# A change to a kernel

A Trainium2 kernel in raw Bass for eight cores. Each change is traced through the code before it is run; then its result is given, and at the end why.

## The inputs

From the reference program:

~~~python
kernel_name = 'mk_recurrent_d1_jaxref_1024_c9a68d'
def setup_inputs(seed: int = 0):
    np.random.seed(seed)
    _w = jnp.asarray
    def _L0_attn_setup():
        import jax, jax.numpy as jnp
        import numpy as np
        B, L, E, H, G, W, D = (2, 4096, 1024, 16, 2, 256, 64)
        def _rope(q, k, sin, cos):
            qe, qo = (q[..., ::2], q[..., 1::2])
            ke, ko = (k[..., ::2], k[..., 1::2])
            q_rot = jnp.concatenate([qe * cos - qo * sin, qe * sin + qo * cos], axis=-1)
            k_rot = jnp.concatenate([ke * cos - ko * sin, ke * sin + ko * cos], axis=-1)
            return (q_rot, k_rot)
        key = jax.random.key(seed)
        ks = jax.random.split(key, 8)
        kv_dim = E // (H // G)
        s = 0.02
        return {'x': jax.random.normal(ks[0], (B, L, E), jnp.float32), 'Wq1': jax.random.normal(ks[1], (E, E), jnp.float32) * s, 'Wq2': jax.random.normal(ks[2], (E, E), jnp.float32) * s, 'Wk1': jax.random.normal(ks[3], (E, kv_dim), jnp.float32) * s, 'Wk2': jax.random.normal(ks[4], (E, kv_dim), jnp.float32) * s, 'Wv': jax.random.normal(ks[5], (E, kv_dim), jnp.float32) * s, 'Wout': jax.random.normal(ks[6], (E, E), jnp.float32) * s, 'bout': jnp.zeros((E,), jnp.float32), 'lq1': jnp.full((D,), 0.1, jnp.float32), 'lk1': jnp.full((D,), 0.1, jnp.float32), 'lq2': jnp.full((D,), -0.1, jnp.float32), 'lk2': jnp.full((D,), -0.1, jnp.float32)}
    _L0_attn_in = _L0_attn_setup()
    def _L0_ffn_setup():
        import jax, jax.numpy as jnp
        import numpy as np
        DIM = 1024
        HIDDEN = 3072
        SCALE = 1.0 / 127.0
        def _dequant(w_int, dtype):
            return w_int.astype(dtype) * jnp.asarray(SCALE, dtype)
        key = jax.random.key(seed)
        k_x, k_g, k_u, k_d = jax.random.split(key, 4)
        x = jax.random.normal(k_x, (4, 2048, DIM), dtype=jnp.float32)
        w_gate = jax.random.randint(k_g, (HIDDEN, DIM), -127, 128, dtype=jnp.int32)
        w_up = jax.random.randint(k_u, (HIDDEN, DIM), -127, 128, dtype=jnp.int32)
        w_down = jax.random.randint(k_d, (DIM, HIDDEN), -127, 128, dtype=jnp.int32)
        return {'x': x, 'w_gate': w_gate, 'w_up': w_up, 'w_down': w_down}
    _L0_ffn_in = _L0_ffn_setup()
    _d = {
        "L0_attn_x": _L0_attn_in["x"],
        "L0_attn_Wq1": _L0_attn_in["Wq1"],
        "L0_attn_Wq2": _L0_attn_in["Wq2"],
        "L0_attn_Wk1": _L0_attn_in["Wk1"],
        "L0_attn_Wk2": _L0_attn_in["Wk2"],
        "L0_attn_Wv": _L0_attn_in["Wv"],
        "L0_attn_Wout": _L0_attn_in["Wout"],
        "L0_attn_bout": _L0_attn_in["bout"],
        "L0_attn_lq1": _L0_attn_in["lq1"],
        "L0_attn_lk1": _L0_attn_in["lk1"],
        "L0_attn_lq2": _L0_attn_in["lq2"],
        "L0_attn_lk2": _L0_attn_in["lk2"],
        "L0_ffn_w_gate": _L0_ffn_in["w_gate"],
        "L0_ffn_w_up": _L0_ffn_in["w_up"],
        "L0_ffn_w_down": _L0_ffn_in["w_down"],
    }
    _x0 = _d["L0_attn_x"]
    _d["L0_attn_x"] = jax.random.normal(jax.random.fold_in(jax.random.key(seed), 1), (2, 16384, 1024), dtype=_x0.dtype)
    del _x0
    return _d
~~~

## The kernel

This version passes the check below. Parts that the changes do not touch are left out, as marked.

~~~python
import numpy as np
from contextlib import ExitStack
import concourse.bass as bass
import concourse.mybir as mybir
from concourse.bass_utils import run_bass_kernel_spmd
F32 = mybir.dt.float32
BF16 = mybir.dt.bfloat16
I32 = mybir.dt.int32
AF = mybir.ActivationFunctionType
ALU = mybir.AluOpType
AX = mybir.AxisListType
B, L, E, H, G, W, D = 2, 16384, 1024, 16, 2, 256, 64
HID = 3072
NCORE = 8
QPC = 4096
NW = 16
AW = 2176
ACH = AW // 128
EPS = 1e-5
HALF127 = 0.5 / 127.0
CY = 0.25 / 127.0 ** 3
BLK = [(0, 512), (512, 512), (1024, 512), (1536, 512), (2048, 128)]
XSLOT = [0, 1, 2, 0, 1]
PBS = ([(0, j) for j in range(6)] + [(1, j) for j in range(6)]
# ... lines 25 to 27 left out
NPB = len(PBS)
PB_OF = {bj: i for i, bj in enumerate(PBS)}
V_AFTER = {14: 0, 17: 1, 26: 2, 35: 3, 37: 4}
T_BEFORE = {2: 4, 3: 5, 4: 6, 5: 7, 10: 8, 12: 9, 14: 10, 16: 11, 19: 12, 21: 13, 23: 14, 25: 15, 26: 16,
            28: 17, 30: 18, 32: 19, 34: 20, 36: 21, 38: 22, 40: 23, 42: 24}
T_OF = {ch: i for i, ch in T_BEFORE.items()}
ST_AFTER = {0: 5, 1: 6, 2: 7}
ST_AFTER.update({T_OF[ch] - 4: ch for ch in range(8, 25)})
TAB_AT = {3: 2, 16: 3, 19: 4}
CAST_AT = {34: 0, 37: 1, 40: 2, 43: 3}
WDC_AT = {12: 0, 17: 1, 22: 2, 27: 3, 32: 4}
WDC_BEAT = {40: 5, 52: 6, 64: 7}
WO_BEAT = 24
Q_AT = {22 + 2 * n: divmod(n, 4) for n in range(8)}
# ... lines 42 to 44 left out
    for ch in range(4):
# ... lines 46 to 55 left out
AUX, NAUX = _aux_numbers()
def _store_counts():
    tot, out = [0, 0, 0, 0], []
    for i, (b, j) in enumerate(PBS):
        tot[i % 4] += 16 * (8 if j == 8 else 1)
        out.append(tot[i % 4])
    return out, tot
EO_AFTER, EO_ALL = _store_counts()
def _x_slots():
    seen, slots, nth = [0, 0, 0, 0], [], []
    for ch in range(17 + 32):
        s = ch % 4 if ch < NP1 else (ch - NP1) % 2
        seen[s] += 1
        slots.append(s)
        nth.append(seen[s])
    return slots, nth
XS, XN = _x_slots()
BEATS = []
for _g in range(4):
    for _m in range(24):
        for _h in range(2):
            BEATS += [("G", _g, _m, _h), ("U", _g, _m, _h)]
    for _h in range(2):
        for _i in range(8):
            _m = _i if _h == 0 else 7 - _i
            BEATS += [("D0", _g, _m, _h), ("D1", _g, _m, _h), ("D2", _g, _m, _h), ("O", _g, _m, _h)]
NB = len(BEATS)
NU = 256
NQD = NU // 4
RL, RA, RT = 3, 6, 7
LV = lambda q: {14: 13, 15: 11, 31: 13}.get(q, 16)
def ub(u):
    if u < 64:
        return (15 * u) // 8
    return 121 + (49 * (u - u % 2 - 64)) // 20 + 2 * (u % 2)
U_AT = {}
for _u in range(NU):
    U_AT.setdefault(ub(_u), []).append(_u)
SCORES_AT = {}
for _u in range(NU):
    SCORES_AT.setdefault(ub(_u - 1) if _u >= 64 and _u % 2 else ub(_u), []).append(_u)
V_AT = {}
for _q in range(NQD):
    _b = ub(4 * _q + 3) + LV(_q)
    V_AT.setdefault(next((x for x in (_b, _b - 1, _b - 2) if x in SCORES_AT), _b), []).append(_q)
def _tenants():
    ffn, ring, by_beat, by_quad = 0, [], {}, {}
    for b in range(NB + 20):
        for q in V_AT.get(b, []):
            by_quad[q] = len(ring)
            ring.append(("a", q + 1))
        if b < NB and BEATS[b][0] in ("G", "U", "D0", "O"):
            by_beat[b] = (len(ring), ffn)
            ring.append(("d", ffn + 1))
            ffn += 1
    return ring, by_beat, by_quad, ffn
RING, RB, RQ, NFF = _tenants()
TH_OF, _n = {}, 0
# ... lines 114 to 117 left out
TH_B = sorted(TH_OF)
O_B = [b for b in range(NB) if BEATS[b][0] == "O"]
O_OF = {b: i for i, b in enumerate(O_B)}
GB = lambda i: 160 * (i // 24) + 4 * (i % 24)
CASTS = lambda i: i < 48
STORED = lambda i: 24 <= i < 48
def _gate_up_loads():
    slots = [(0, 1, 2, 5, 3, 4)[i % 6] if i < 18 else i % 3 for i in range(96)]
    nth = [sum(1 for j in range(i + 1) if slots[j] == s and CASTS(j) == CASTS(i)) for i, s in enumerate(slots)]
    prev = [max([j for j in range(i) if slots[j] == s], default=-1) for i, s in enumerate(slots)]
    return slots, nth, prev
WS, WN, WPREV = _gate_up_loads()
LATE_CAST = {}
# ... lines 131 to 134 left out
FFN_OF = lambda b: RB[b][1]
# ... lines 136 to 146 left out
        uses.append((s, sum(1 for x in loads if x[1] == s)))
    return loads, uses
WD_LOADS, WD_USES = _down_loads()
def _tables():
    inv = np.exp(np.arange(0, D, 2, dtype=np.float64) * (-np.log(10000.0) / D))
    freqs = np.concatenate([inv, inv, inv, inv])
    tabs = []
    for qq in range(4):
        ang = freqs[:, None] * (2048 * qq + np.arange(AW, dtype=np.float64))[None, :]
        s, c = np.sin(ang).astype(np.float32), np.cos(ang).astype(np.float32)
        tabs.append(np.ascontiguousarray(np.stack([s, c], axis=1)))
    return tabs
def build_nc():
    nc = bass.Bass("TRN2", target_bir_lowering=False, dynamic_dma_scratch_size=8192)
    ap = lambda name, shape, dt, kind: nc.dram_tensor(name, shape, dt, kind=kind).ap()
# ... lines 162 to 177 left out
    with ExitStack() as ctx:
        mksem = lambda n: ctx.enter_context(nc.semaphore(n))
        at = [(nc.sbuf_base + 31) // 32 * 32]
        def sb(name, shape, dt, over=None):
            size = int(np.prod(shape[1:])) * (2 if dt == BF16 else 4)
            off = at[0] if over is None else over
            if over is None:
                at[0] += (size + 31) // 32 * 32
            return nc.alloc_sbuf_tensor_at(name, shape, dt, offset=off)
        ident = sb("ident", [128, 128], BF16)
        zbias = sb("zbias", [128, 1], F32)
        ones1 = sb("ones1", [1, 128], F32)
        nhalf = sb("nhalf", [128, 1], F32)
        lamt = sb("lamt", [128, 8], F32)
        dots = sb("dots", [1, 130], F32)
        bo_sb = sb("bo_sb", [128, 16], F32)
        bnb = sb("bnb", [128, 2, 12], F32)
        mvb = sb("mvb", [128, 2, 2], F32)
        veps = sb("veps", [128, 2], F32)
        rstd = sb("rstd", [128, 49], F32)
        nmr = sb("nmr", [128, 49], F32)
        negm = sb("negm", [128, 4, 4], F32)
        zs = sb("zs", [128, 4, 4], F32)
        rz = sb("rz", [128, 4, 4], F32)
        o_h = at[0]
        h_sb = sb("h_sb", [128, 24, 1024], BF16)
        w_pair = [sb(f"w_pair{j}", [128, 8, 2, 128], BF16, over=o_h + 4096 * j) for j in range(9)]
        wv_sb = sb("wv_sb", [128, 8, 128], BF16, over=o_h + 4096 * 9)
        o_a = at[0]
        a_sb = [sb(f"a_sb{i}", [128, 8, 512], BF16) for i in range(3)]
        xna = [sb(f"xna{i}", [128, 8, 512], BF16, over=o_a + 8192 * i) for i in range(3)]
        xn_fm = sb("xn_fm", [128, 8, 1024], BF16)
# ... lines 210 to 214 left out
        wo_sb = sb("wo_sb", [128, 8, 8, 128], BF16)
        k_sb = sb("k_sb", [128, 2, AW], BF16)
        v_tm = sb("v_tm", [128, ACH, 128], BF16)
        q_sb = [sb(f"q_sb{i}", [128, 2, 8, 256], BF16) for i in range(2)]
        o_p = at[0]
        p_sb = [sb(f"p_sb{i}", [128, 2, 2, 256], BF16) for i in range(4)]
# ... lines 221 to 227 left out
        o_th = at[0]
        th = [sb(f"th{i}", [128, 512], F32) for i in range(2)]
        gg = [sb(f"gg{i}", [128, 512], F32) for i in range(2)]
        xrow += [sb(f"xrow{i + 2}", [128, E], F32, over=o_th + 4096 * i) for i in range(2)]
        hu = [sb(f"hu{i}", [128, 512], BF16) for i in range(2)]
        xr = [sb(f"xr{i}", [128, E], BF16) for i in range(2)]
        o_xt = at[0]
        xt = [sb(f"xt{i}", [128, 512], F32) for i in range(3)]
        lv_sb = sb("lv_sb", [1, 256], F32, over=o_xt)
        ps = [ctx.enter_context(nc.psum_tensor(f"ps{i}", [128, 2, 512], F32)) for i in range(4)]
        aux_bank = lambda n: ps[3][:, n % 2, :]
        ring_bank = lambda r: (ps[3], ps[3], ps[2], ps[2])[r % 4][:, r % 2, :]
        score_ps = lambda u: ps[u % 2][:].rearrange("p h (a k) -> p h a k", k=256)
        s_const = mksem("s_const")
        s_iden = mksem("s_iden")
        s_lv = mksem("s_lv")
        s_bo = mksem("s_bo")
        s_bs = mksem("s_bs")
        s_lm = mksem("s_lm")
        s_le = mksem("s_le")
        s_lc = mksem("s_lc")
        s_x = [mksem(f"s_x{i}") for i in range(4)]
# ... lines 250 to 271 left out
        s_wd = [mksem(f"s_wd{i}") for i in range(3)]
        s_xl = [mksem(f"s_xl{i}") for i in range(3)]
        s_so = [mksem(f"s_so{i}") for i in range(3)]
        s_ff = mksem("s_ff")
        s_th = mksem("s_th")
        s_dr = mksem("s_dr")
        s_ox = mksem("s_ox")
        s_s = mksem("s_s")
        s_mx = mksem("s_mx")
        s_p = mksem("s_p")
        s_rz = mksem("s_rz")
        s_pl = mksem("s_pl")
        s_A = mksem("s_A")
        s_T = [mksem(f"s_T{i}") for i in range(3)]
        s_av = mksem("s_av")
        s_ae = mksem("s_ae")
        rows_of = lambda ch: (x_attn[ch * 128:(ch + 1) * 128, :] if ch < ACH
                              else x_ffn[(ch - ACH) * 128:(ch - ACH + 1) * 128, :])
        unit = lambda u: (u // 16, (u // 8) % 2, u % 8)
        rows_beat = lambda ch: 160 * ((ch - NP1) // 8) + 90 + 7 * ((ch - NP1) % 8)
        ROWS_AT = {rows_beat(ch): ch for ch in range(NP1, 49)}
        def await_slot(e, i):
            if WPREV[i] >= 0:
                e.wait_ge(s_ff, FFN_OF(GB(WPREV[i]) + 3) + 1)
                await_store(e, WPREV[i])
        def await_tile(e, i):
            e.wait_ge((s_wc if CASTS(i) else s_w)[WS[i]], 16 * WN[i])
        def await_store(e, i):
            if STORED(i):
                e.wait_ge(s_gs[i % 8], 16 * ((i % 24) // 8 + 1))
        with nc.Block("all") as blk:
            @blk.sync
            def _(e):
                def load_rows(ch):
                    if 4 <= ch < 8:
                        e.wait_ge(s_no, ch - 3)
                    if ch >= NP1:
                        e.wait_ge(s_no, ch - 3 if ch == NP1 + 1 else ch - 1 if ch > NP1 + 1 else ch)
                    e.dma_start(out=xrow[XS[ch]][:], in_=rows_of(ch)).then_inc(s_x[XS[ch]], 16)
                def load_table(b):
                    tb, tn = BLK[b]
                    if b >= 3:
                        e.wait_ge(s_rv, PB_OF[b - 3, 8] + 1)
                    e.dma_start(out=tab_sb[b % 3][:, :, 0:tn],
                                in_=tab[:, :, tb:tb + tn]).then_inc(s_tab[b % 3], 16)
                def store_heads(i):
# ... lines 318 to 320 left out
                    if j < 8:
                        e.dma_start(out=scr_q[j, :, :, tb:tb + tn],
                                    in_=eo[i % 4][:, :, 0:tn]).then_inc(s_eo[i % 4], 16)
                        return
                    for a in range(4):
                        for o in range(2):
                            p0 = 64 * (a % 2) + 32 * o
                            e.dma_start(out=k_sb[p0:p0 + 32, a // 2, tb:tb + tn],
                                        in_=eo[i % 4][32 * a:32 * a + 32, o, 0:tn]).then_inc(s_eo[i % 4], 16)
                def load_q_part(pi, part):
                    h, o = divmod(part, 2)
                    n = 256 if pi < 8 else 128
                    rows = scr_q.rearrange("j (g h d) o t -> h o d (j g) t", g=2, h=2)[h, o]
                    e.dma_start(out=q_sb[pi % 2][32 * part:32 * part + 32, :, :, 0:n].rearrange("p a c t -> p (a c) t"),
                                in_=rows[:, :, 256 * pi:256 * pi + n]).then_inc(s_q[pi % 2], 16)
                def load_q(pi):
                    await_q(pi)
                    e.wait_ge(s_s, (4 * (pi - 2) + 2) * 8 + 8)
                    for part in range(4):
                        load_q_part(pi, part)
                def await_q(pi):
                    done = {}
                    for j in range(8):
                        i = PB_OF[pi // 2, j]
                        done[i % 4] = max(done.get(i % 4, 0), EO_AFTER[i])
                    for k in done:
                        e.wait_ge(s_eo[k], done[k])
                def load_gu(i):
                    await_slot(e, i)
                    await_store(e, i % 24 + 24)
                    e.dma_start(out=wgu[WS[i]][:], in_=scr_gu[i % 24]).then_inc(s_w[WS[i]], 16)
                def store_gu(i):
                    await_tile(e, i)
                    e.dma_start(out=scr_gu[i % 24], in_=wgu[WS[i]][:]).then_inc(s_gs[i % 8], 16)
                def load_wd(l):
                    m, s, after = WD_LOADS[l]
                    if l < 8:
                        e.wait_ge(s_cd[m], 16)
                    if l < 3:
                        tenant = max(i for i in range(18) if WS[i] == 3 + s)
                        e.wait_ge(s_ff, FFN_OF(GB(tenant) + 3) + 1)
                        await_store(e, tenant)
                    if after >= 0:
                        e.wait_ge(s_ff, FFN_OF(O_B[after]) + 1)
                    e.dma_start(out=wd_sb[s][:], in_=scr_wd[m]).then_inc(s_wd[s], 16)
                def transpose_rows(ch):
                    e.wait_ge(s_no, ch + 1)
                    c, g = (ch - ACH) % 8, (ch - ACH) // 8
                    e.wait_ge(s_ff, FFN_OF(160 * (g - 1) + 95) + 1)
                    e.dma_start_transpose(out=xn_fm[:, :, 128 * c:128 * c + 128],
                                          in_=xr[ch % 2][:]).then_inc(s_xt[ch % 2], 16)
                def transpose_pair(v):
                    qd = v // 2
                    if v == 0:
                        for s in range(4):
                            e.wait_ge(s_eo[s], EO_ALL[s])
                    if v % 2 == 0 and qd >= 2:
                        e.wait_ge(s_av, qd - 1)
                    e.wait_ge(s_A, 2 * v + 2)
                    e.dma_start_transpose(out=dT[qd % 2][:, 8 * (v % 2):8 * (v % 2) + 8, :],
                                          in_=d_sb[v % 3][:]).then_inc(s_T[v % 3], 16)
                def load_xt(o):
                    pz, m = o // 8, BEATS[O_B[o]][2]
                    if o >= 3:
                        e.wait_ge(s_so[o % 3], 16 * (o // 3))
                    e.dma_start(out=xt[o % 3][:], in_=x_res[pz, m]).then_inc(s_xl[o % 3], 16)
                def store_out(o):
                    pz, m = o // 8, BEATS[O_B[o]][2]
                    e.wait_ge(s_ox, o + 1)
                    e.dma_start(out=out[pz, m], in_=xt[o % 3][:]).then_inc(s_so[o % 3], 16)
# ... lines 391 to 406 left out
                for b in range(NB + 20):
                    for v in range(NU // 2):
                        if ub(2 * v + 1) + RT == b:
                            transpose_pair(v)
                    for i in range(24, 96):
                        if b == GB(WPREV[i]) + 4 and not CASTS(i):
                            load_gu(i)
                    for i in range(48):
                        if b == GB(i) + 1 and STORED(i):
                            store_gu(i)
                    for pi in range(2, 9):
                        if b == ub((4 * (pi - 2) + 2) * 8 + 7) + 2:
                            load_q(pi)
                    if b in ROWS_AT:
                        load_rows(ROWS_AT[b])
                    if b - 6 in ROWS_AT:
                        transpose_rows(ROWS_AT[b - 6])
                    while wd_next < len(WD_LOADS) and b >= (
                            76 + 4 * wd_next if WD_LOADS[wd_next][2] < 0 else O_B[WD_LOADS[wd_next][2]] + 1):
                        load_wd(wd_next)
                        wd_next += 1
                    for o in range(64):
                        if b == O_B[o] + 4:
                            store_out(o)
                        if b == (70 + 2 * o if o < 3 else O_B[o - 3] + 7):
                            load_xt(o)
                for s in range(3):
                    e.wait_ge(s_so[s], 16 * len(range(s, 64, 3)))
            @blk.gpsimd
            def _(e):
                def load_pair(j):
                    e.dma_start(out=w_pair[j][:].rearrange("p (r a) b c -> p r (a b c)", r=4),
                                in_=wqk[j].rearrange("p (r k) -> p r k", r=4),
                                max_dma_last_dim=2048).then_inc(s_wp[j], 16)
                def inverse_deviation(ch):
                    e.wait_ge(s_ve, ch + 1)
                    e.tensor_tensor(rstd[:, ch:ch + 1], veps[:, ch % 2:ch % 2 + 1], nhalf[:],
                                    ALU.pow).then_inc(s_pw, 1)
                    e.wait_ge(s_pw, ch + 1)
                    e.tensor_scalar(nmr[:, ch:ch + 1], mvb[:, ch % 2, 0:1], rstd[:, ch:ch + 1], -1.0,
                                    ALU.mult, ALU.mult).then_inc(s_nm, 1)
                def cast_gu(i):
                    await_slot(e, i)
                    if i == 3:
                        e.wait_ge(s_rv, PB_OF[2, 8] + 1)
                    if i in (4, 5):
                        e.wait_ge(s_rv, NPB)
                    e.dma_start(out=wgu[WS[i]][:].rearrange("p (r a) c -> p r (a c)", r=4),
                                in_=wgu_i[i % 24].rearrange("p (r k) -> p r k", r=4),
                                max_dma_last_dim=2048).then_inc(s_wc[WS[i]], 16)
                def convert_down(m):
                    e.dma_start(out=scr_wd[m].rearrange("p (a k) -> p a k", a=6),
                                in_=wd_i[m].rearrange("p (a k) -> p a k", a=6),
                                max_dma_last_dim=2048).then_inc(s_cd[m], 16)
                def rotate(i):
                    tn = BLK[PBS[i][0]][1]
                    e.wait_ge(s_rv, i + 1)
                    if i >= 4:
                        e.wait_ge(s_eo[i % 4], EO_AFTER[i - 4])
                    e.tensor_tensor(eo[i % 4][:, 0, 0:tn], r12[i % 2][:, 0, 0:tn], r12[i % 2][:, 1, 0:tn],
                                    ALU.subtract)
                    e.tensor_tensor(eo[i % 4][:, 1, 0:tn], r34[i % 2][:, 0, 0:tn], r34[i % 2][:, 1, 0:tn],
                                    ALU.add).then_inc(s_rq, 1)
                def scale_rows(u):
                    r = u % 4
                    e.wait_ge(s_rz, u + 1)
                    if u == 0:
                        e.wait_ge(s_lc, 4)
                    for h in range(2):
                        e.tensor_scalar(p_sb[r][:, h, 0, :], p_sb[r][:, h, 0, :], rz[:, r, 2 * h:2 * h + 1], CY,
                                        ALU.mult, ALU.mult)
                        ins = e.tensor_scalar(p_sb[r][:, h, 1, :], p_sb[r][:, h, 1, :],
                                              rz[:, r, 2 * h + 1:2 * h + 2], lamt[:, 1:2], ALU.mult, ALU.mult)
                        if h == 1:
                            ins.then_inc(s_pl, 1)
                def add_x(o):
                    e.wait_ge(s_dr, FFN_OF(O_B[o]) + 1)
                    e.wait_ge(s_xl[o % 3], 16 * (o // 3 + 1))
                    e.tensor_tensor(xt[o % 3][:], gg[o % 2][:], xt[o % 3][:], ALU.add).then_inc(s_ox, 1)
# ... lines 486 to 519 left out
            def _(e):
                def transposes(ch):
                    n = AUX["t", ch]
                    e.wait_ge(s_no, ch + 1)
                    if n >= 2:
                        e.wait_ge(s_ax, n - 1)
                    dst = aux_bank(n).bitcast(BF16)
                    for k in range(8):
                        ins = e.transpose(dst[:, k * 128:(k + 1) * 128], xr[ch % 2][:, k * 128:(k + 1) * 128],
                                          ident[:])
                        if k == 7:
                            ins.then_inc(s_au, 1)
                def project(i):
                    b, j = PBS[i]
# ... lines 534 to 538 left out
                    for o in range(2):
                        for k in range(8):
                            ins = e.matmul(ps[i % 3][:, o, 0:tn], w_pair[j][:, k, o, :],
                                           xna[XSLOT[b]][:, k, 0:tn], start=(k == 0), stop=(k == 7))
                            if o == 1 and k == 7:
                                ins.then_inc(s_pj, 1)
                def project_v(b):
                    n = AUX["v", b]
                    e.wait_ge(s_wv, 16)
                    e.wait_ge(s_ax, n - 1)
                    nc_ = BLK[b][1] // 128
                    for c in range(nc_):
                        for k in range(8):
                            ins = e.matmul(aux_bank(n)[:, c * 128:(c + 1) * 128],
                                           xna[XSLOT[b]][:, k, c * 128:(c + 1) * 128], wv_sb[:, k, :],
                                           start=(k == 0), stop=(k == 7))
                            if c == nc_ - 1 and k == 7:
                                ins.then_inc(s_au, 1)
                def take_bank(r):
                    if r < 2:
                        e.wait_ge(s_ax, NAUX)
                    elif r < 4:
                        e.wait_ge(s_rv, NPB)
                    else:
                        who, n = RING[r - 4]
                        if who == "a":
                            e.wait_ge(s_ae, n)
                        else:
                            e.wait_ge(s_dr, n)
                def scores(u):
                    n, qt, c = unit(u)
                    ch = n + qt
                    if u < 2:
                        e.wait_ge(s_rv, NPB - 2 + u)
                    else:
                        e.wait_ge(s_p, u - 1)
                    if u % 8 == 0:
                        e.wait_ge(s_q[(ch // 2) % 2], 64 * (ch // 4 + 1))
                        for b in range((n + 1) // 4 + 1):
                            i = PB_OF[b, 8]
                            e.wait_ge(s_eo[i % 4], EO_AFTER[i])
                    for p in range(2):
                        for h in range(2):
                            ins = e.matmul(score_ps(u)[:, h, p, :],
                                           q_sb[(ch // 2) % 2][64 * h:64 * h + 64, p, c,
                                                               128 * (ch % 2):128 * (ch % 2) + 128],
                                           k_sb[64 * h:64 * h + 64, p, 128 * n:128 * n + 256],
                                           start=(p == 0), stop=(p == 1))
                            if p == 1 and h == 1:
                                ins.then_inc(s_s, 1)
                def values(qd):
                    n = qd // 4
                    take_bank(RQ[qd])
                    for v in (2 * qd, 2 * qd + 1):
                        e.wait_ge(s_T[v % 3], 16 * (v // 3 + 1))
                    dst = ring_bank(RQ[qd])
                    src = dT[qd % 2][:].rearrange("p (u h k) q -> p u h k q", h=2, k=2)
                    for kb in range(2):
                        for h in range(2):
                            ins = e.matmul(dst[64 * h:64 * h + 64, :], v_tm[:, n + kb, 64 * h:64 * h + 64],
                                           src[:, :, h, kb, :], start=(kb == 0), stop=(kb == 1))
                            if kb == 1 and h == 1:
                                ins.then_inc(s_av, 1)
                def gate_up(b, up):
                    g, m, half = BEATS[b][1:]
                    i = 24 * g + m
                    take_bank(RB[b][0])
                    if half == 0 and not up:
                        await_tile(e, i)
                        if m == 0 and g == 0:
                            e.wait_ge(s_ax, AUX["t", NP1 - 1] + 1)
                        elif m == 0:
                            e.wait_ge(s_xt[0], 64 * g)
                            e.wait_ge(s_xt[1], 64 * g)
                    for k in range(8):
                        ins = e.matmul(ring_bank(RB[b][0]), wgu[WS[i]][:, 8 * up + k, :],
                                       xn_fm[:, k, 512 * half:512 * half + 512], start=(k == 0), stop=(k == 7))
                        if k == 7:
                            ins.then_inc(s_ff, 1)
                def down(b, part):
                    g, m, half = BEATS[b][1:]
                    b0 = b - part
                    o = O_OF[b0 + 3]
                    if part == 0:
                        take_bank(RB[b0][0])
                        e.wait_ge(s_wd[WD_USES[o][0]], 16 * WD_USES[o][1])
                        if o % 8 == 0:
                            e.wait_ge(s_dr, FFN_OF(160 * g + 4 * 15 + 2 * half + 1) + 1)
                    if part == 2 and o % 8 == 0:
                        e.wait_ge(s_dr, FFN_OF(160 * g + 4 * 23 + 2 * half + 1) + 1)
                    for k in range(8 * part, 8 * part + 8):
                        ins = e.matmul(ring_bank(RB[b0][0]), wd_sb[WD_USES[o][0]][:, k, :],
                                       h_sb[:, k, 512 * half:512 * half + 512], start=(k == 0), stop=(k == 23))
                        if k == 23:
                            ins.then_inc(s_ff, 1)
                def project_out(b):
                    g, m, half = BEATS[b][1:]
                    hh = 2 * g + half
                    take_bank(RB[b][0])
                    if O_OF[b] == 0:
                        e.wait_ge(s_wo, 16)
                    if O_OF[b] % 8 == 0:
                        e.wait_ge(s_ae, 8 * (hh + 1))
                    for c in range(8):
                        ins = e.matmul(ring_bank(RB[b][0]), wo_sb[:, m, c, :], a_sb[hh % 3][:, c, :],
                                       start=(c == 0), stop=(c == 7))
                        if c == 7:
                            ins.then_inc(s_ff, 1)
                e.wait_ge(s_lm, 2)
                e.matmul(aux_bank(0)[:, 0:2], ones1[:], dots[:, 128:130], start=True, stop=True).then_inc(s_au, 1)
                e.wait_ge(s_iden, 16)
                for ch in range(4):
# ... lines 651 to 657 left out
                for b in range(NB):
                    for u in SCORES_AT.get(b, []):
                        scores(u)
                    for q in V_AT.get(b, []):
# ... lines 662 to 672 left out
            def _(e):
                def statistics(ch):
                    par, buf = ch % 2, xrow[XS[ch]]
                    e.wait_ge(s_x[XS[ch]], 16 * XN[ch])
                    if ch >= 2:
                        e.wait_ge(s_nm, ch - 1)
                    e.bn_stats(bnb[:, par, 0:6], buf[:, 0:512])
                    e.bn_stats(bnb[:, par, 6:12], buf[:, 512:1024]).then_inc(s_st, 1)
                    e.wait_ge(s_st, ch + 1)
                    e.bn_aggr(mvb[:, par, :], bnb[:, par, :]).then_inc(s_mv, 1)
                    e.wait_ge(s_mv, ch + 1)
                    e.tensor_scalar(veps[:, par:par + 1], mvb[:, par, 1:2], EPS, None, ALU.add).then_inc(s_ve, 1)
                def rope(i):
# ... lines 686 to 690 left out
                    if i >= 2:
                        e.wait_ge(s_rq, i - 1)
                    src, tb = ps[i % 3][:, :, 0:tn], tab_sb[b % 3]
                    if j < 8:
                        e.tensor_tensor(r12[i % 2][:, :, 0:tn], src, tb[:, ::-1, 0:tn], ALU.mult)
                        e.tensor_tensor(r34[i % 2][:, :, 0:tn], src, tb[:, 0:2, 0:tn], ALU.mult).then_inc(s_rv, 1)
                    else:
                        e.scalar_tensor_tensor(r12[i % 2][:, :, 0:tn], src, 0.125, tb[:, ::-1, 0:tn],
                                               ALU.mult, ALU.mult)
                        e.scalar_tensor_tensor(r34[i % 2][:, :, 0:tn], src, 0.125, tb[:, 0:2, 0:tn],
                                               ALU.mult, ALU.mult).then_inc(s_rv, 1)
                def maxima(u):
                    e.wait_ge(s_s, u + 1)
                    e.tensor_reduce(negm[:, u % 4, :].rearrange("p (a b) -> p a b", b=2), score_ps(u),
                                    AX.X, ALU.max, negate=True).then_inc(s_mx, 1)
                def reciprocals(u):
                    e.wait_ge(s_p, u + 1)
                    e.reciprocal(rz[:, u % 4, :], zs[:, u % 4, :]).then_inc(s_rz, 1)
                def combine(u):
                    v = u // 2
                    e.wait_ge(s_pl, u + 1)
                    if v >= 3:
                        e.wait_ge(s_T[v % 3], 16 * (v // 3))
                    e.tensor_tensor(d_sb[v % 3][:, 512 * (u % 2):512 * (u % 2) + 512].rearrange("p (h k) -> p h k", h=2),
                                    p_sb[u % 4][:, :, 0, :], p_sb[u % 4][:, :, 1, :], ALU.add).then_inc(s_A, 1)
                def gate(b):
                    i = TH_OF[b]
                    e.wait_ge(s_th, i + 1)
                    e.scalar_tensor_tensor(hu[(b // 2) % 2][:], th[i % 2][:], 1.0, ring_bank(RB[b][0]),
                                           ALU.add, ALU.mult).then_inc(s_dr, 1)
                def up(b):
                    g, m, half = BEATS[b][1:]
                    e.wait_ge(s_ff, FFN_OF(b) + 1)
                    e.wait_ge(s_dr, FFN_OF(b))
                    e.tensor_tensor(h_sb[:, m, 512 * half:512 * half + 512], ring_bank(RB[b][0]),
                                    hu[((b - 1) // 2) % 2][:], ALU.mult).then_inc(s_dr, 1)
                def gate_down(b):
                    i, o = TH_OF[b], O_OF[b + 3]
                    e.wait_ge(s_th, i + 1)
                    if o == 0:
                        e.wait_ge(s_bs, 1)
                    if o >= 2:
                        e.wait_ge(s_ox, o - 1)
                    e.scalar_tensor_tensor(gg[o % 2][:], th[i % 2][:], 1.0, ring_bank(RB[b][0]),
                                           ALU.add, ALU.mult).then_inc(s_dr, 1)
                def gated(b):
                    m, o = BEATS[b][2], O_OF[b]
                    e.wait_ge(s_ff, FFN_OF(b) + 1)
                    e.wait_ge(s_dr, FFN_OF(b))
                    e.scalar_tensor_tensor(gg[o % 2][:], ring_bank(RB[b][0]), bo_sb[:, 8 + m:9 + m], gg[o % 2][:],
                                           ALU.add, ALU.mult).then_inc(s_dr, 1)
# ... lines 742 to 748 left out
                e.tensor_reduce(dots[:, 128:129], dots[:, 0:64], AX.X, ALU.add)
                e.tensor_reduce(dots[:, 129:130], dots[:, 64:128], AX.X, ALU.add).then_inc(s_lm, 1)
                for ch in range(4):
                    statistics(ch)
# ... lines 753 to 756 left out
                e.wait_ge(s_lc, 2)
                e.tensor_scalar(lamt[:, 6:7], lamt[:, 5:6], 0.1, 0.9, ALU.max, ALU.min).then_inc(s_lc, 1)
                e.wait_ge(s_lc, 3)
                e.tensor_scalar(lamt[:, 1:2], lamt[:, 6:7], -CY, None, ALU.mult).then_inc(s_lc, 1)
# ... lines 761 to 786 left out
            def _(e):
                def normalise(ch):
                    e.wait_ge(s_nm, ch + 1)
                    if 2 <= ch < NP1 + 2:
                        e.wait_ge(s_au, AUX["t", ch - 2] + 1)
                    elif ch >= NP1 + 2:
                        e.wait_ge(s_xt[ch % 2], 16 * ((ch - 2 - NP1) // 2 + 1))
                    e.activation(xr[ch % 2][:], xrow[XS[ch]][:], AF.Identity, bias=nmr[:, ch:ch + 1],
                                 scale=rstd[:, ch:ch + 1]).then_inc(s_no, 1)
                def load_rows(ch):
                    e.wait_ge(s_no, ch - 3)
                    e.dma_start(out=xrow[XS[ch]][:], in_=rows_of(ch)).then_inc(s_x[XS[ch]], 16)
                def evict_rows(ch):
# ... lines 800 to 810 left out
                    e.activation(dst, aux_bank(n).bitcast(BF16).rearrange("p (k t) -> p k t", k=8), AF.Identity,
                                 bias=zbias[:], scale=1.0).then_inc(s_ax, 1)
                def evict_v(b):
                    n, tn = AUX["v", b], BLK[b][1]
                    e.wait_ge(s_au, n + 1)
                    e.activation(v_tm[:, 4 * b:4 * b + tn // 128, :].rearrange("p a b -> p (a b)"),
                                 aux_bank(n)[:, 0:tn], AF.Identity, bias=zbias[:], scale=1.0).then_inc(s_ax, 1)
                def tanh(b):
                    i = TH_OF[b]
                    e.wait_ge(s_ff, FFN_OF(b) + 1)
                    if i >= 2:
                        e.wait_ge(s_dr, FFN_OF(TH_B[i - 2]) + 1)
                    e.activation(th[i % 2][:], ring_bank(RB[b][0]), AF.Tanh, bias=zbias[:],
                                 scale=HALF127 if BEATS[b][0] == "G" else CY).then_inc(s_th, 1)
                def exps(u, h):
                    if h == 0:
                        e.wait_ge(s_mx, u + 1)
                        if u == 0:
                            e.wait_ge(s_rq, NPB)
                        if u >= 4:
                            e.wait_ge(s_A, u - 3)
                    for p in range(2):
                        i = 2 * h + p
                        ins = e.activation(p_sb[u % 4][:, h, p, :], score_ps(u)[:, h, p, :], AF.Exp,
                                           bias=negm[:, u % 4, i:i + 1], scale=1.0,
                                           accum_out=zs[:, u % 4, i:i + 1])
                        if i == 3:
                            ins.then_inc(s_p, 1)
                def evict_a(qd):
                    t, ch = divmod(qd, 2)
                    n, qt = divmod(t, 2)
                    hh = n // 2
                    tok = 256 * (n % 2) + 128 * qt
                    e.wait_ge(s_av, qd + 1)
                    if hh >= 3 and qd % 8 == 0:
                        e.wait_ge(s_ff, FFN_OF(O_B[8 * (hh - 3) + 7]) + 1)
                    e.activation(a_sb[hh % 3][:, 4 * ch:4 * ch + 4, tok:tok + 128],
                                 ring_bank(RQ[qd]).rearrange("p (c q) -> p c q", c=4), AF.Identity,
                                 bias=zbias[:], scale=1.0).then_inc(s_ae, 1)
                e.dma_start(out=lv_sb[:], in_=lvec).then_inc(s_lv, 16)
                e.wait_ge(s_const, 1)
                e.wait_ge(s_au, 1)
                e.activation(lamt[:, 2:4], aux_bank(0)[:, 0:2], AF.Exp, bias=zbias[:], scale=1.0).then_inc(s_le, 1)
                e.wait_ge(s_le, 1)
                e.activation(lamt[:, 7:8], zbias[:], AF.Identity, bias=zbias[:], scale=1.0).then_inc(s_ax, 1)
                for ch in range(4):
                    normalise(ch)
# ... lines 858 to 866 left out
                    if i in V_AFTER:
                        evict_v(V_AFTER[i])
                for b in range(NB + 20):
                    if 1 <= b <= NB and BEATS[b - 1][0] == "G":
                        tanh(b - 1)
                    if 3 <= b <= NB + 2 and BEATS[b - 3][0] == "D0":
                        tanh(b - 3)
                    for u in U_AT.get(b, []):
                        exps(u, 0)
                        if u >= 64 and u % 2:
                            exps(u, 1)
                    for u in U_AT.get(b - 1, []):
                        if u < 64 or u % 2 == 0:
                            exps(u, 1)
                    for q in V_AT.get(b - 1, []):
                        evict_a(q)
                    if b - 4 in ROWS_AT:
                        normalise(ROWS_AT[b - 4])
    return nc
_BUILD_CACHE = {}
def _get_nc():
    if "nc" not in _BUILD_CACHE:
        _BUILD_CACHE["nc"] = build_nc()
    return _BUILD_CACHE["nc"]
def make_in_maps(x, wq1, wq2, wk1, wk2, wv, wout, bout, lvec, wg, wu, wd):
    c = np.ascontiguousarray
    tabs = _tables()
    heads = lambda w, n: w.reshape(8, 128, n, 32, 2)
    q1, q2, k1, k2 = heads(wq1, 16), heads(wq2, 16), heads(wk1, 2), heads(wk2, 2)
    pairs = [q[:, :, 4 * j:4 * j + 4] for q in (q1, q2) for j in range(4)]
    pairs.append(np.concatenate([k1, k2], axis=2))
    wqk = c(np.stack([t.transpose(1, 0, 4, 2, 3).reshape(128, 2048) for t in pairs]))
    wv_t = c(wv.reshape(8, 128, 128).transpose(1, 0, 2).reshape(128, 1024))
    wo_t = c(wout.reshape(8, 128, 8, 128).transpose(1, 2, 0, 3).reshape(128, 8192))
    tile = lambda w: w.reshape(24, 128, 8, 128).transpose(0, 3, 2, 1)
    wgu = c(np.concatenate([tile(wg), tile(wu)], axis=2).reshape(24, 128, 2048))
    wd_t = c(wd.reshape(8, 128, 24, 128).transpose(0, 3, 2, 1).reshape(8, 128, 3072))
# ... lines 904 to 906 left out
    for core in range(NCORE):
# ... lines 908 to 930 left out
    for core in range(NCORE):
# ... lines 932 to 936 left out
~~~

## The check

Each version is built for the chip and then run in the instruction-level simulator with its race detector on. The run must end, and the outputs must be finite and agree with the reference within bounds. A version can fail by a data race, a semaphore race, a deadlock, NaN or inf, wrong values, a read of memory that it has not written, or a refusal by the build. The simulator fills memory that was never written with NaN and refuses most reads of bytes that still belong to an earlier tile.

## Change 1, to the kernel above

~~~diff
--- before.py
+++ after.py
@@ -82,7 +82,21 @@
 NB = len(BEATS)
 NU = 256
 NQD = NU // 4
+def unit(u):
+    if u < 64:
+        return u // 16, (u // 8) % 2, u % 8
+    if u < 72:
+        return 4, 0, u - 64
+    if u < 248:
+        r = u - 72
+        return 4 + r // 16 + r % 2, 1 - r % 2, (r % 16) // 2
+    return 15, 1, u - 248
+MERGED = lambda u: 72 <= u < 248
+PAIRED = lambda u: u >= 64
 RL, RA, RT = 3, 6, 7
+CHUNK = lambda u: unit(u)[0] + unit(u)[1]
+Q_LAST = {pi: max(u for u in range(NU) if CHUNK(u) // 2 == pi) for pi in range(9)}
+A_DONE = [1 + max(u // 4 for u in range(NU) if unit(u)[0] // 2 == hh) for hh in range(8)]
 LV = lambda q: {14: 13, 15: 11, 31: 13}.get(q, 16)
 def ub(u):
     if u < 64:
@@ -93,7 +107,7 @@
     U_AT.setdefault(ub(_u), []).append(_u)
 SCORES_AT = {}
 for _u in range(NU):
-    SCORES_AT.setdefault(ub(_u - 1) if _u >= 64 and _u % 2 else ub(_u), []).append(_u)
+    SCORES_AT.setdefault(ub(_u - 1) if PAIRED(_u) and _u % 2 else ub(_u), []).append(_u)
 V_AT = {}
 for _q in range(NQD):
     _b = ub(4 * _q + 3) + LV(_q)
@@ -234,10 +248,16 @@
         o_xt = at[0]
         xt = [sb(f"xt{i}", [128, 512], F32) for i in range(3)]
         lv_sb = sb("lv_sb", [1, 256], F32, over=o_xt)
-        ps = [ctx.enter_context(nc.psum_tensor(f"ps{i}", [128, 2, 512], F32)) for i in range(4)]
+        ps_all = ctx.enter_context(nc.psum_tensor("ps_all", [128, 8, 512], F32))
+        ps = [ps_all[:, 2 * i:2 * i + 2, :] for i in range(4)]
         aux_bank = lambda n: ps[3][:, n % 2, :]
         ring_bank = lambda r: (ps[3], ps[3], ps[2], ps[2])[r % 4][:, r % 2, :]
-        score_ps = lambda u: ps[u % 2][:].rearrange("p h (a k) -> p h a k", k=256)
+        merged_ps = lambda p, h: ps_all[:, 2 * p + h, 0:384]
+        def score_ps(u):
+            if MERGED(u):
+                k0 = 128 * (u % 2)
+                return ps_all[:, 0:4, k0:k0 + 256].rearrange("q (a h) k -> q h a k", h=2)
+            return ps[u % 2].rearrange("p h (a k) -> p h a k", k=256)
         s_const = mksem("s_const")
         s_iden = mksem("s_iden")
         s_lv = mksem("s_lv")
@@ -287,7 +307,6 @@
         s_ae = mksem("s_ae")
         rows_of = lambda ch: (x_attn[ch * 128:(ch + 1) * 128, :] if ch < ACH
                               else x_ffn[(ch - ACH) * 128:(ch - ACH + 1) * 128, :])
-        unit = lambda u: (u // 16, (u // 8) % 2, u % 8)
         rows_beat = lambda ch: 160 * ((ch - NP1) // 8) + 90 + 7 * ((ch - NP1) % 8)
         ROWS_AT = {rows_beat(ch): ch for ch in range(NP1, 49)}
         def await_slot(e, i):
@@ -335,7 +354,7 @@
                                 in_=rows[:, :, 256 * pi:256 * pi + n]).then_inc(s_q[pi % 2], 16)
                 def load_q(pi):
                     await_q(pi)
-                    e.wait_ge(s_s, (4 * (pi - 2) + 2) * 8 + 8)
+                    e.wait_ge(s_s, Q_LAST[pi - 2] + 1)
                     for part in range(4):
                         load_q_part(pi, part)
                 def await_q(pi):
@@ -415,7 +434,7 @@
                         if b == GB(i) + 1 and STORED(i):
                             store_gu(i)
                     for pi in range(2, 9):
-                        if b == ub((4 * (pi - 2) + 2) * 8 + 7) + 2:
+                        if b == ub(Q_LAST[pi - 2]) + 2:
                             load_q(pi)
                     if b in ROWS_AT:
                         load_rows(ROWS_AT[b])
@@ -568,31 +587,49 @@
                 def scores(u):
                     n, qt, c = unit(u)
                     ch = n + qt
+                    if MERGED(u) and u % 2:
+                        return
                     if u < 2:
                         e.wait_ge(s_rv, NPB - 2 + u)
+                    elif MERGED(u) or MERGED(u - 2):
+                        e.wait_ge(s_p, u - u % 2)
                     else:
                         e.wait_ge(s_p, u - 1)
                     if u % 8 == 0:
                         e.wait_ge(s_q[(ch // 2) % 2], 64 * (ch // 4 + 1))
-                        for b in range((n + 1) // 4 + 1):
+                        for b in range(min(ch + 1, ACH - 1) // 4 + 1):
                             i = PB_OF[b, 8]
                             e.wait_ge(s_eo[i % 4], EO_AFTER[i])
                     for p in range(2):
                         for h in range(2):
-                            ins = e.matmul(score_ps(u)[:, h, p, :],
-                                           q_sb[(ch // 2) % 2][64 * h:64 * h + 64, p, c,
-                                                               128 * (ch % 2):128 * (ch % 2) + 128],
-                                           k_sb[64 * h:64 * h + 64, p, 128 * n:128 * n + 256],
-                                           start=(p == 0), stop=(p == 1))
+                            qs = q_sb[(ch // 2) % 2][64 * h:64 * h + 64, p, c, 128 * (ch % 2):128 * (ch % 2) + 128]
+                            if MERGED(u):
+                                ins = e.matmul(merged_ps(p, h), qs, k_sb[64 * h:64 * h + 64, p, 128 * n:128 * n + 384],
+                                               start=True, stop=True)
+                            else:
+                                ins = e.matmul(score_ps(u)[:, h, p, :], qs,
+                                               k_sb[64 * h:64 * h + 64, p, 128 * n:128 * n + 256],
+                                               start=(p == 0), stop=(p == 1))
                             if p == 1 and h == 1:
-                                ins.then_inc(s_s, 1)
+                                ins.then_inc(s_s, 2 if MERGED(u) else 1)
                 def values(qd):
-                    n = qd // 4
+                    n = unit(4 * qd)[0]
                     take_bank(RQ[qd])
                     for v in (2 * qd, 2 * qd + 1):
                         e.wait_ge(s_T[v % 3], 16 * (v // 3 + 1))
                     dst = ring_bank(RQ[qd])
                     src = dT[qd % 2][:].rearrange("p (u h k) q -> p u h k q", h=2, k=2)
+                    if MERGED(4 * qd):
+                        for w in range(2):
+                            for kb in range(2):
+                                for h in range(2):
+                                    ins = e.matmul(dst[64 * h:64 * h + 64, 256 * w:256 * w + 256],
+                                                   v_tm[:, n + w + kb, 64 * h:64 * h + 64],
+                                                   src[:, w::2, h, kb, :],
+                                                   start=(w == 0 and kb == 0), stop=(w == 1 and kb == 1))
+                                    if w == 1 and kb == 1 and h == 1:
+                                        ins.then_inc(s_av, 1)
+                        return
                     for kb in range(2):
                         for h in range(2):
                             ins = e.matmul(dst[64 * h:64 * h + 64, :], v_tm[:, n + kb, 64 * h:64 * h + 64],
@@ -638,7 +675,7 @@
                     if O_OF[b] == 0:
                         e.wait_ge(s_wo, 16)
                     if O_OF[b] % 8 == 0:
-                        e.wait_ge(s_ae, 8 * (hh + 1))
+                        e.wait_ge(s_ae, A_DONE[hh])
                     for c in range(8):
                         ins = e.matmul(ring_bank(RB[b][0]), wo_sb[:, m, c, :], a_sb[hh % 3][:, c, :],
                                        start=(c == 0), stop=(c == 7))
@@ -837,15 +874,24 @@
                         if i == 3:
                             ins.then_inc(s_p, 1)
                 def evict_a(qd):
-                    t, ch = divmod(qd, 2)
-                    n, qt = divmod(t, 2)
-                    hh = n // 2
-                    tok = 256 * (n % 2) + 128 * qt
+                    n, qt, c = unit(4 * qd)
+                    hh, tok = n // 2, 256 * (n % 2) + 128 * qt
                     e.wait_ge(s_av, qd + 1)
-                    if hh >= 3 and qd % 8 == 0:
-                        e.wait_ge(s_ff, FFN_OF(O_B[8 * (hh - 3) + 7]) + 1)
-                    e.activation(a_sb[hh % 3][:, 4 * ch:4 * ch + 4, tok:tok + 128],
-                                 ring_bank(RQ[qd]).rearrange("p (c q) -> p c q", c=4), AF.Identity,
+                    if MERGED(4 * qd) and n % 2 == 1 and hh >= 2 and c == 0:
+                        e.wait_ge(s_ff, FFN_OF(O_B[8 * (hh - 2) + 7]) + 1)
+                    if not MERGED(4 * qd):
+                        e.activation(a_sb[hh % 3][:, c:c + 4, tok:tok + 128],
+                                     ring_bank(RQ[qd]).rearrange("p (c q) -> p c q", c=4), AF.Identity,
+                                     bias=zbias[:], scale=1.0).then_inc(s_ae, 1)
+                        return
+                    src = ring_bank(RQ[qd]).rearrange("p (w c q) -> p w c q", w=2, c=2)
+                    if n % 2 == 0:
+                        e.activation(a_sb[hh % 3][:, c:c + 2, 128:384].rearrange("p c (w q) -> p w c q", w=2),
+                                     src, AF.Identity, bias=zbias[:], scale=1.0).then_inc(s_ae, 1)
+                        return
+                    e.activation(a_sb[hh % 3][:, c:c + 2, 384:512], src[:, 0], AF.Identity,
+                                 bias=zbias[:], scale=1.0)
+                    e.activation(a_sb[(hh + 1) % 3][:, c:c + 2, 0:128], src[:, 1], AF.Identity,
                                  bias=zbias[:], scale=1.0).then_inc(s_ae, 1)
                 e.dma_start(out=lv_sb[:], in_=lvec).then_inc(s_lv, 16)
                 e.wait_ge(s_const, 1)
@@ -873,10 +919,10 @@
                         tanh(b - 3)
                     for u in U_AT.get(b, []):
                         exps(u, 0)
-                        if u >= 64 and u % 2:
+                        if PAIRED(u) and u % 2:
                             exps(u, 1)
                     for u in U_AT.get(b - 1, []):
-                        if u < 64 or u % 2 == 0:
+                        if not PAIRED(u) or u % 2 == 0:
                             exps(u, 1)
                     for q in V_AT.get(b - 1, []):
                         evict_a(q)
~~~

### Trace

1. The diff, hunk by hunk.
- Module level: new `unit`, `MERGED` (u 72..247), `PAIRED`, `CHUNK`, `Q_LAST`, `A_DONE`. `SCORES_AT` uses `PAIRED`. `ub`, `LV` and `V_AT` stay.
- PSUM: one `ps_all` of 8 banks, `ps[i]` as slices, `merged_ps`, and a new `score_ps` over banks 0-3 for merged units.
- The local `unit` goes.
- `load_q` and its beat use `Q_LAST`.
- `scores`: odd merged units return, 384-column matmuls, `s_s` += 2, new `s_p` wait, changed K-block wait.
- `values`: merged branch over `dT`, `v_tm` and the ring bank, one `s_av`.
- `project_out`: waits `s_ae` for `A_DONE[hh]`.
- `evict_a`: new destinations in `a_sb`, new `s_ff` wait.
- Activation loop: `PAIRED` in place of literals.

2. Units. u=72 gives r=0: (4,1,0), chunk 5. u=73 gives (5,0,0), chunk 5 as well. u=88 and 89 give (5,1,0) and (6,0,0), chunk 6. u=247 gives r=175: (15,0,7). u=248 gives (15,1,0). Units 64..71 give (4,0,c). Every (n, qt, c) with n from 4 to 15 occurs once, and each merged pair shares one chunk of q.

3. Score addresses. Bank 2p+h holds K columns 128n..128n+383. Unit 72 reads 0:256 and unit 73 reads 128:384, which is K from 128·5. The rearrange `(a h)` with h=2 gives bank 2a+h, matching `2 * p + h`. At n=14 the read ends at 1792+384=2176=AW. Each matmul has its own bank with `start=True`, and 384 fp32 fit one 2 KiB bank. Closed.

4. Reuse of banks 0-3. u=72 waits `s_p` ≥ 72, so exps 70 and 71 are done. u=74 waits 74. Leaving the range, u=248 and 249 both wait 248, since `MERGED(u - 2)` holds. u=250 waits 249, which covers ps[0]. The increment of 2 at u=72 brings `s_s` to 74, enough for `maxima(73)`. Closed for writes.

5. Could the readers of one pair meet in a bank? `exps(72, 0)` waits `s_mx` ≥ 73 and `s_A` ≥ 69, while `maxima(73)` waits only `s_s` ≥ 74. ScalarE and VectorE may then read banks 0-3 together. The Trainium skill's PSUM page counts two reads by different engines in one bank and quadrant as a collision. The Vector loop (lines 761 to 786) is left out, so an intervening wait there cannot be excluded. Both are reads, so the data itself is unaltered in program terms. This remains a possible conflict, not a certain one.

6. Query loads. `Q_LAST[0]`=23 and `Q_LAST[1]`=55, the former values. `Q_LAST[2]` is the last unit of chunks 4 and 5: u=87 (r=15). `s_s` reaches 88 at scores(86), and `load_q(4)` waits 88. Its first reader is chunk 8 at u=120 (r=48, n=7, qt=1). Closed. The K-block wait covers block min(ch+1,16)//4; at ch=5 that is blocks 0 and 1, holding K columns up to 1023, and columns 512..895 are read. Closed.

7. Values. Quad 18 is units 72..75: w=0 takes units 72 and 74, w=1 takes 73 and 75. `src[:, w::2, h, kb, :]` is 2×128=256 columns, and `v_tm` index n+w+kb matches. Does `start` only at w=0 harm w=1? It clears the whole bank on the quadrants of that h, so the first w=1 matmul finds clear bits and overwrites its disjoint columns. The two h halves lie in different quadrants. Closed.

8. Eviction. For n=4 the tokens are 128:384 of hh=2. For n=5 they are 384:512 of hh=2 and 0:128 of hh=3, whose slot 0 was read by pass 0. The wait at c=0 is `O_B[8 * (hh - 2) + 7]`, the end of pass 0. The later quads of the same n follow on the same queue. Closed for overwriting.

9. `A_DONE` against the order of the PE stream. The new unit order finishes a token block later: is every quad that `project_out` now awaits issued before that beat?
- hh=0 and hh=1: last units 31 and 63, so 8 and 16, as before.
- hh=2: n=5, qt=1 ends at r=30, u=102, quad 25, so 26. `ub(103)` = 121 + 49·38//20 + 2 = 121+93+2 = 216; plus LV 16 gives 232. The first O beat of pass 2 is 160+96+3=259. It fits.
- hh=3: n=7, qt=1 comes from r//16=3 with r even, ending at r=62, u=134, quad 33, so `A_DONE[3]`=34. Before it was 32.

10. Beats for hh=3. Group g=1 starts at 160, its G/U beats fill 160..255, half 0 fills 256..287, and half 1 starts at 288. Its first O is beat 291, `O_OF`=24, so `O_OF[b] % 8 == 0` holds and the PE waits `s_ae` ≥ 34.
Quad 31: `ub(127)` = 121+49·62//20+2 = 121+151+2 = 274, plus LV(31)=13 gives 287. The old requirement of 32 was met there, just in time.
Quad 32: `ub(131)` = 121+161+2 = 284, plus 16 gives 300.
Quad 33: `ub(135)` = 121+171+2 = 294, plus 16 gives 310. The adjustment in `V_AT` lowers a beat by at most 2, so these are at least 298 and 308.

11. Can quads 32 and 33 be issued elsewhere? The PE loop is `for b in range(NB):` with scores and then `for q in V_AT.get(b, [])`, in order; `RING` is built on the same beats. At beat 291 only quads up to 31 have been issued. `evict_a(32)` waits `s_av` ≥ 33, which only `values(32)` on the blocked PE stream can supply. Hence `s_ae` stops at 32 and the wait for 34 never ends. No other engine increments `s_ae`. The Trainium skill's PSUM page states that MATMULs start and complete in program order, so nothing later can slip past.

12. hh=4: last u=166, quad 41, `ub(167)`+16 = 388 before beat 419, which is fine. hh=5: u=198, quad 49, `ub(199)`+16 = 121+328+2+16 = 467, after beat 451. The same fault would recur there.

13. Weighing. Step 5 is a possible bank conflict that depends on unseen lines, and it would be met earlier, from u=72. Steps 9 to 11 are certain on every schedule: the PE waits at beat 291 for evictions of values it would itself issue at about 300 and 310. Arithmetic and addressing otherwise hold. The forecast is a hang at the first `project_out` of pass 3.

Verdict before the run: it deadlocks (chance of passing: 3 in 100).

### Result

The version failed with a data race.

~~~text
PsumBankConflict: PSUM bank conflict (core 0): Activation READ(ps_all) and the earlier DVE READ(ps_all) both use PSUM bank 0, partitions 0-31, and nothing orders them: the earlier instruction is DVE instruction #565 and engine Activation is only synchronized with DVE instructions through #561.
Prior Instruction I-13264 : DVE TensorReduce out=[dt.float32@negm_55_set+4:[[16, 128], [1, 4]]] in=[dt.float32@ps_all_set+128:[[4096, 128], [512, 2], [1024, 2], [1, 256]]] op=AluOpType.max axis=AxisListType.X negate=True  update:S[s_mx]++1
Current Instruction I-16570 : ACT Activation out=[dt.bfloat16@p_sb0_93_set:[[1024, 128], [1, 256]], dt.float32@zs_56_set:[[16, 128], [1, 1]]] in=[dt.float32@ps_all_set:[[4096, 128], [1, 256]], dt.float32@negm_55_set:[[16, 128], [1, 1]], 1, 0] func=ActivationFunctionType.Exp 
~~~

## Trying a fix

Step 5 found this: DVE #565 is `maxima(73)` (`negm` offset 4, `ps_all` offset 128), against Activation `exps(72, 0)` in bank 0. Order it by `s_p`. Steps 9 to 12's deadlock also needs mending: unmerge (7,1), (8,0), (11,1), (12,0) and await `a_sb` slots.

~~~diff
--- before.py
+++ after.py
@@ -86,11 +86,12 @@
     if u < 64:
         return u // 16, (u // 8) % 2, u % 8
-    if u < 72:
-        return 4, 0, u - 64
-    if u < 248:
-        r = u - 72
-        return 4 + r // 16 + r % 2, 1 - r % 2, (r % 16) // 2
-    return 15, 1, u - 248
-MERGED = lambda u: 72 <= u < 248
+    n0, s = 4 * (u // 64), u % 64
+    if s < 8:
+        return n0, 0, s
+    if s < 56:
+        r = s - 8
+        return n0 + r // 16 + r % 2, 1 - r % 2, (r % 16) // 2
+    return n0 + 3, 1, s - 56
+MERGED = lambda u: u >= 64 and 8 <= u % 64 < 56
 PAIRED = lambda u: u >= 64
 RL, RA, RT = 3, 6, 7
@@ -739,4 +740,6 @@
                 def maxima(u):
                     e.wait_ge(s_s, u + 1)
+                    if MERGED(u) and u % 2:
+                        e.wait_ge(s_p, u)
                     e.tensor_reduce(negm[:, u % 4, :].rearrange("p (a b) -> p a b", b=2), score_ps(u),
                                     AX.X, ALU.max, negate=True).then_inc(s_mx, 1)
@@ -881,4 +884,6 @@
                         e.wait_ge(s_ff, FFN_OF(O_B[8 * (hh - 2) + 7]) + 1)
                     if not MERGED(4 * qd):
+                        if hh >= 3 and qd % 8 == 0:
+                            e.wait_ge(s_ff, FFN_OF(O_B[8 * (hh - 3) + 7]) + 1)
                         e.activation(a_sb[hh % 3][:, c:c + 4, tok:tok + 128],
                                      ring_bank(RQ[qd]).rearrange("p (c q) -> p c q", c=4), AF.Identity,
~~~

`maxima(73)` now follows both halves of `exps(72)`, and `exps(73)` already follows it, so the shared banks have one reader at a time. `A_DONE[3]` and `A_DONE[5]` return to 32 and 48, whose quads are issued by beats 287 and 447, before 291 and 451. The new `s_p` wait could deadlock if the left-out Vector loop places odd maxima too early; three instructions between #561 and #565 suggest it does not. Chance of passing: 77 in 100.

The patched version passed the check.

The run confirms that `maxima` and `exps` of merged units no longer meet in banks 0-3, and that no hang remains; it was not run on a chip. The patch cures both faults. It gives up overlap of the odd reduce with the even exponentials, and the merging of 32 of 176 units. The forecast guessed the Vector loop's placement from #561 and #565. No run tested the regrouping or the `a_sb` wait alone. No other printed place needs mending.

## Why change 1 failed

The deciding rule, in the message and the Trainium skill's PSUM page alike, is that two engines must not access one bank and quadrant together, even for reads. Before the change, `ps[u % 2]` gave adjacent units different banks. On a chip the scores read could be wrong whenever the two reads overlap. For the hang the rule is that an in-order stream must not wait for a count that depends on its own later instructions.

The trace in hindsight. Step 5 found the exact pair, then weakened it: "Both are reads, so the data itself is unaltered in program terms." The page it cited says colliding readers mostly get wrong data. It leaned on a possible wait in the left-out Vector loop; the message shows that nothing there ordered the two.

Step 13 admitted that this conflict is met from u=72, yet ranked the wait at beat 291 above it.

The hang of steps 9 to 11 recounts correctly: `A_DONE[3]` is 34, while quads 32 and 33 come no earlier than beats 298 and 308. It was never seen in a run, since the conflict stopped the first one. The patched version removes its cause: its `unit` closes every group of 64, so `A_DONE[3]` is 32 and `A_DONE[5]` is 48. That regrouping also makes unmerged quads 32 and 48 the first writers of their `a_sb` slots, which is why `evict_a` was given its old kind of `s_ff` wait back.

To carry over. When two work units are merged into shared PSUM banks, check that one unit's reader on one engine is ordered against the other unit's reader on another engine, since read against read counts. Rank a conflict met early above a hang that lies later in the stream.
